# A change to a kernel

A Trainium2 kernel in raw Bass. Each change is traced through the code before it is run; then its result is given, and at the end why.

## The inputs

From the reference program:

~~~python
kernel_name = 'mk_vit_tower_d1_tok_img256_r4_ccaee5'
~~~

The reference program's inputs, by name, type and shape:

~~~text
x: float32 [4, 64, 56, 56]
L0_tok_w1: float32 [192, 64]
L0_tok_b1: float32 [192]
L0_tok_w2: float32 [64, 64]
L0_tok_b2: float32 [64]
L0_tok_pos_emb: float32 [7, 7]
L0_attn_Wq: float32 [64, 64]
L0_attn_Wk: float32 [64, 64]
L0_attn_Wv: float32 [64, 64]
L0_ffn_Wr: float32 [64, 8]
L0_ffn_br: float32 [8]
L0_ffn_W1: float32 [8, 64, 128]
L0_ffn_b1: float32 [8, 128]
L0_ffn_W2: float32 [8, 128, 64]
L0_ffn_b2: float32 [8, 64]
L0_ffn_gamma: float32 [64]
L0_ffn_beta: float32 [64]
~~~

## The kernel

This version passes the check below. Parts that the changes do not touch are left out, as marked.

~~~python
import math
import numpy as np
import concourse.bass as bass
from concourse import mybir
from contextlib import ExitStack
F32 = mybir.dt.float32
F16 = mybir.dt.float16
BF16 = mybir.dt.bfloat16
I32 = mybir.dt.int32
LOW = F16
ALU = mybir.AluOpType
ACT = mybir.ActivationFunctionType
AX = mybir.AxisListType
B, C, HT = 4, 64, 56
WS, NH = 4, 8
WT = WS * WS
NTOK = HT * HT
NW = HT // WS
NPAIR = NW * NW // 2
TILES = -(-NTOK // 128)
UT = 5
UPB = TILES // UT
UNITS = B * UPB
UP = UT * 4
UC = UP * WT
UTOK = UT * 128
HF = UTOK // 2
NE, NF = 8, 128
EPS = 1e-5
RW = HT + 2
RAWW = 6 + HT * RW + 2
KC = 512
NKC = 3
UPRIGHT = 12
REST = NTOK - 128 * UPRIGHT - KC * NKC
CAPACITY = float(math.ceil(B * NTOK * 1.25 / NE))
HEAD_ROWS = 20
C_ID, C_REP, C_HEAD, C_EDGE = 0, 128, 256, 264
C_RANK = C_EDGE + TILES * WT
C_DIAG = C_RANK + NE
C_END = C_DIAG + B
def constants():
    p = np.arange(128)
    c = np.zeros((128, C_END), np.float32)
    c[:, C_ID:C_ID + 128] = np.eye(128)
    m = np.arange(32)
    for j in range(4):
        c[:, C_REP + 32 * j:C_REP + 32 * j + 32] = (p[:, None] // 64 == m[None] // WT) & (p[:, None] % 64 // WT == j) & (p[:, None] % WT == m[None] % WT)
    c[:, C_HEAD:C_HEAD + NH] = p[:, None] % NH == np.arange(NH)[None]
    half = WS // 2
    edge = np.zeros((128, TILES, WT), np.float32)
    for t in range(TILES):
        for q in range(128):
            pair = 4 * t + q // 32
            if pair >= NPAIR:
                continue
            wi, wj = pair // (NW // 2), 2 * (pair % (NW // 2)) + q % 32 // 16
            qi, qj = q % WT // WS, q % WS
            for k in range(WT):
                ki, kj = k // WS, k % WS
                if (wi == NW - 1 and (qi >= half) != (ki >= half)) or (wj == NW - 1 and (qj >= half) != (kj >= half)):
                    edge[q, t, k] = -1e30
    c[:, C_EDGE:C_EDGE + TILES * WT] = edge.reshape(128, -1)
    c[:, C_RANK:C_RANK + NE] = NE - np.arange(NE)[None]
    c[:, C_DIAG:C_DIAG + B] = p[:, None] == np.arange(B)[None]
    return c
W_Q, W_K, W_V, W_O, W_BV, W_B2, W_POS, W_BQ, W_BK = 0, 128, 256, 384, 512, 576, 640, 656, 657
W_END = 658
def vit_tower(nc, x, wts, Wq, Wk, Wv, Wr, br, W1, b1_t, W2, fb2, gamma, beta, cst, out, tok):
    ctx = ExitStack()
    with ctx:
        def sb(name, shape, dt=F32):
            return ctx.enter_context(nc.sbuf_tensor(name, shape, dt))
        def sem(name):
            return ctx.enter_context(nc.semaphore(name))
        two = ctx.enter_context(nc.psum_tensor("banks34", [128, 1024], F32))
        bank = [two[:, 512 * (i - 3):512 * (i - 3) + 512] if i in (3, 4) else ctx.enter_context(nc.psum_tensor(f"bank{i}", [128, 512], F32)) for i in range(8)]
# ... lines 78 to 82 left out
        cs = sb("cs", [128, C_END])
        id16 = sb("id16", [128, 128], F16)
        bias = sb("bias", [128, TILES, WT])
# ... lines 86 to 94 left out
        ident = cs[:, C_ID:C_ID + 128]
        scr = sb("scr", [128, 22300])
        at = [0]
        def cut(n, dt=F32):
            words = n if dt in (F32, I32) else -(-n // 2)
            a = scr[:, at[0]:at[0] + words]
            at[0] += words
            assert at[0] <= 22300, at[0]
            return a if dt == F32 else a.bitcast(dt)
# ... lines 104 to 120 left out
        GROUP = 5
        NP = 2 * GROUP
        GROUPS = TILES // GROUP
        p32 = [cut(UTOK) for _ in range(NP)]
# ... lines 125 to 132 left out
        xt3 = [cut(384) for _ in range(2)]
        hs = [[cut(UTOK) for _ in range(2)] for _ in range(2)]
        y1 = cut(UT * C)
        yo = [cut(UT * C).rearrange("p (t c) -> p t c", c=C) for _ in range(2)]
        y2 = [cut(UT * C) for _ in range(2)]
        w2f = ln_q[:, 0:C]
        wd = cut(NE * (NF + 2 * C)).rearrange("p (e c) -> p e c", e=NE)
        w1d, w2d = wd[:, :, 0:NF], wd[:, :, NF:NF + 2 * C]
        b1d = cut(NE)
        pick = [cut(128) for _ in range(NE)]
        pick1 = [p32[e // 5][:, 128 * (e % 5):128 * (e % 5) + 128] for e in range(NE)]
        gelu1 = cut(1)
        gate = cut(2 * B)
        acc3t = cut(B)
        rt = cut(160)
        cf = cut(2 * B * NE * 2)
        ln_s3 = [ln_s, cut(6 * UT)]
        ln_c3 = [ln_c[:, :], cut(UT * C)]
        w1s = cut(B * 2 * NF).rearrange("p (n f) -> p n f", f=NF)
        w2s = cut(B * 2 * C).rearrange("p (n c) -> p n c", c=C)
        b1s = cut(B * 2)
        b2s = cut(B * C).rearrange("p (b c) -> p b c", c=C)
        wq2, wk2, wv2 = (sb(n, [64, 128]) for n in ("wq2", "wk2", "wv2"))
        an = sb("an", [128, 128])
# ... lines 157 to 162 left out
        ones = sb("ones", [128, 128])
        S = {n: sem(n) for n in (
            "consts_loaded",
            "win_weights_loaded",
            "glob_weights_loaded",
            "expert_weights_loaded",
            "band_ordered",
            "vector_chain",
            "scalar_chain",
# ... lines 172 to 218 left out
            "router_step_tensor",
            "logits_shifted",
            "router_exp_ready",
            "diagonal_ready",
            "diagonal_ready_vector",
            "expert_added",
            "gelu_loaded",
            "first_weights_ready",
            "second_weights_ready",
            "hidden_sums_ready",
            "hidden_ready",
# ... lines 230 to 241 left out
            def __init__(self, eng, name):
                self.eng, self.sem, self.n = eng, S[name], 0
            def __call__(self, ins, lag=0, meanwhile=None):
                self.n += 1
                ins.then_inc(self.sem, 1)
                if meanwhile:
                    meanwhile()
                if self.n > lag:
                    self.eng.wait_ge(self.sem, self.n - lag)
        def halves(ap):
            return ap.rearrange("p (n q) -> p n q", q=WT)
        def bc(ap, shape):
            return ap.to_broadcast(shape)
        def tk(ap, c=C):
            return ap.rearrange("p (t c) -> p t c", c=c)
        def unit_tiles(u):
            return slice(u * UT, u * UT + UT)
        PAIRS = UT * NKC
# ... lines 260 to 293 left out
        WRITES = {"E": 2, "M": 2, "L": 1, "Q": 1, "T": 1, "F": 1, "V": 0}
        WRITE_NS = {"E": 272, "M": 108, "L": 160, "Q": 410, "T": 350, "F": 550}
        READ_NS = {"E": 425, "M": 607, "L": 420, "Q": 900, "T": 450, "F": 1400}
# ... lines 297 to 318 left out
        STAGES = 6
        def unit_of(it, stage):
            u = it - stage
            return u if 0 <= u < UNITS else None
        def bands_needed(u):
            b, s_ = u // UPB, u % UPB
            return NW * b + min(NW, -(-UP * (s_ + 1) // (NW // 2)))
        def band_rows(u):
            s_ = u % UPB
            return list(range(8 * UT * s_ // NW, min(NW, 8 * UT * (s_ + 1) // NW)))
        def band(b, a_):
            return (out[b].rearrange("(a i b j) c -> a b i (j c)", a=NW, i=WS, b=NW)[a_],
                    tok[b].rearrange("(n i j) c -> n i (j c)", i=WS, j=WS)[a_ * NW:(a_ + 1) * NW])
        def out_bank(kind, i, n, part=0):
            return bank[bank_of[kind, i, n, part]]
        SIDES = ((0, 2), (1, 3, 4))
        SIDE_AT = (0, 256)
        def hidden_at(i):
            side = next(z for z in range(2) if i in SIDES[z])
            return SIDE_AT[side] + 128 * SIDES[side].index(i)
        def chosen(n):
            return bank[7 if n == 1 else 1]
        @block.sync
        def _(sp):
            def load_x(b):
                head = HEAD_ROWS if b == 0 else 0
                image = []
                for hf in range(2):
                    off = 4 * (1 - hf)
                    image.append(raw[b % 2][64 * hf:64 * hf + 64, off:off + HT * RW].rearrange("p (r c) -> p r c", c=RW))
                    if head:
                        sp.dma_start(image[hf][:, 0:head, 0:HT], x[b, :, 2:2 + head, :]).then_inc(S["image_head_loaded"], 16)
                for hf, im in enumerate(image):
                    sp.dma_start(im[:, head:HT - 2, 0:HT], x[b, :, 2 + head:HT, :]).then_inc(S[f"image_loaded{b % 2}"], 16)
                    sp.dma_start(im[:, HT - 2:HT, 0:HT], x[b, :, 0:2, :]).then_inc(S[f"image_loaded{b % 2}"], 16)
            sp.dma_start(wt[:, :], wts).then_inc(S["win_weights_loaded"], 16)
            load_x(0)
            load_x(1)
            for d, s in ((wq2, Wq), (wk2, Wk), (wv2, Wv)):
                for hf in range(2):
                    sp.dma_start(d[:, 64 * hf:64 * hf + 64], s).then_inc(S["glob_weights_loaded"], 16)
            sp.dma_start(wr[:, :], Wr).then_inc(S["glob_weights_loaded"], 16)
            sp.dma_start(brr[:, :], br.to_broadcast([B, NE])).then_inc(S["glob_weights_loaded"], 16)
            sp.dma_start(gar[:, :], gamma.to_broadcast([128, C])).then_inc(S["glob_weights_loaded"], 16)
            sp.dma_start(ber[:, :], beta.to_broadcast([128, C])).then_inc(S["glob_weights_loaded"], 16)
            for b in range(2, B):
                sp.wait_ge(S["band_ordered"], NW * (b - 1))
                load_x(b)
            sp.wait_ge(S["window_phase_done"], 1)
            for hf in range(2):
                sp.dma_start(w1d[64 * hf:64 * hf + 64], W1.rearrange("e d f -> d e f")).then_inc(S["expert_weights_loaded"], 16)
            sp.dma_start(w2d[:, :, 0:C], W2.rearrange("e f d -> f e d")).then_inc(S["expert_weights_loaded"], 16)
            sp.dma_start(b1d, b1_t).then_inc(S["expert_weights_loaded"], 16)
            sp.dma_start(w2d[:, :, C:2 * C], fb2.rearrange("(o e) d -> o e d", o=1).to_broadcast([128, NE, C])).then_inc(S["expert_weights_loaded"], 16)
            def bands(u):
                sp.wait_ge(S[f"tokens_out{u % 2}"], 16 * (u // 2 + 1))
                for a_ in band_rows(u)[0::2 if u == UNITS - 1 else 1]:
                    dst, src = band(u // UPB, a_)
                    sp.dma_start(dst, src).then_inc(S["out_stored"], 16)
            for u in range(UNITS):
                sp.wait_ge(S["out_ready"], u + 1)
                dst = tok[u // UPB].rearrange("(t p) c -> p t c", p=128)[:, u % UPB * UT:u % UPB * UT + UT, :]
                sp.dma_start(dst, yo[u % 2]).then_inc(S[f"tokens_out{u % 2}"], 16)
                if u >= 1:
                    bands(u - 1)
            bands(UNITS - 1)
            sp.wait_ge(S["out_stored"], 16 * B * NW)
# ... lines 386 to 388 left out
        def _(g):
# ... lines 390 to 415 left out
            def s_shift(u):
                g.wait_ge(S["scores_max_ready"], 2 * u + 2)
                s = s1.rearrange("p (n k) -> p n k", k=WT)
                g.tensor_tensor(s, s, bc(mx.rearrange("p (n o) -> p n o", o=1), [128, UT * NH, WT]), ALU.subtract).then_inc(S["scores_shifted"], 1)
                g.wait_ge(S["scores_shifted"], u + 1)
            def p_norm(u):
                g.wait_ge(S["win_exp_ready"], 2 * u + 2)
                g.tensor_tensor(pn.rearrange("p (n k) -> p n k", k=WT), pn.rearrange("p (n k) -> p n k", k=WT),
                                bc(rden.rearrange("p (n o) -> p n o", o=1), [128, UT * NH, WT]), ALU.mult).then_inc(S["win_probs_ready"], 1)
                g.wait_ge(S["win_probs_ready"], u + 1)
            def root(n, stats):
                var, y = (stats[:, k * UT:(k + 1) * UT] for k in (3, 4))
                g.wait_ge(S["variance_ready"], n + 1)
                g.tensor_tensor(y, var, nhalf[:, :], ALU.pow).then_inc(S["root_ready"], 1)
# ... lines 430 to 459 left out
            def add_beta(i):
                g.wait_ge(S["expert_input_ready"], i + 1)
                hu = h[:, unit_tiles(i), :]
                ch(g.tensor_tensor(hu, hu, bc(ber[:, :].rearrange("p (o c) -> p o c", o=1), [128, UT, C]), ALU.add))
# ... lines 464 to 471 left out
            def out_rest(u):
# ... lines 473 to 475 left out
                if u >= 2:
                    g.wait_ge(S[f"tokens_out{u % 2}"], 16 * (u // 2))
                g.tensor_tensor(yo[u % 2], y3, h[:, unit_tiles(u), :], ALU.add).then_inc(S["out_ready"], 1)
                g.wait_ge(S["out_ready"], u + 1)
            def add_second_bias(u):
                g.wait_ge(S["expert_input_transposed"], u + 1)
                g.wait_ge(S["second_weights_ready"], 2 * (u // UPB) + 2)
                x3u = x3[:, unit_tiles(u), :]
                g.tensor_tensor(x3u, x3u, bc(b2s[:, u // UPB, :].rearrange("p (o c) -> p o c", o=1), [128, UT, C]), ALU.add).then_inc(S["residual_biased"], 1)
            add_second_bias(0)
            add_second_bias(1)
# ... lines 487 to 494 left out
        def _(a):
# ... lines 496 to 500 left out
            def out_t_copy(u):
                a.wait_ge(S["win_out_transposed"], u + 1)
                if u >= 1:
                    a.wait_ge(S["projection_ready"], u)
                a.activation(ots, bank[7][:, 0:384], ACT.Copy).then_inc(S["win_out_t_copied"], 1)
# ... lines 506 to 513 left out
            def probs_t_copy(u):
                a.wait_ge(S["probs_transposed"], u + 1)
                if u >= 1:
                    a.wait_ge(S["win_out_ready"], u)
                a.activation(pts.rearrange("p n (w k) -> p n w k", k=WT)[:, :, 0::2, :],
                             two[:, 0:UTOK].rearrange("p (n w k) -> p n w k", w=2, k=WT), ACT.Copy).then_inc(S["probs_t_copied"], 1)
            def bias_keys(u):
                a.wait_ge(S["keys_projected"], u + 1)
                if u >= 1:
                    a.wait_ge(S["key_head_masked"], 8 * u)
                a.activation(kk, bank[1][:, 0:UC], ACT.Identity, bias=bkc).then_inc(S["keys_biased"], 1)
            def win_exp(u):
                a.wait_ge(S["scores_shifted"], u + 1)
                if u >= 1:
                    a.wait_ge(S["probs_transposed"], u)
                a.activation(pn, s1, ACT.Exp).then_inc(S["win_exp_ready"], 1)
            def tokens_t_copy(u):
                a.wait_ge(S["tokens_transposed"], u + 1)
                a.activation(xt[:, u * UTOK:(u + 1) * UTOK], bank[2][:, :].bitcast(F16)[:, 0:UTOK], ACT.Copy).then_inc(S["tokens_t_copied"], 1)
            def out_copy(u):
                a.wait_ge(S["win_out_ready"], u + 1)
                if u >= 1:
                    a.wait_ge(S["win_out_transposed"], u)
                a.activation(o[:, 0:UT * C], bank[0][:, 0:UT * C], ACT.Copy).then_inc(S["win_out_picked"], 1)
# ... lines 538 to 554 left out
            def q_high(i, hf):
                if i >= 3 and hf == 0:
                    a.wait_ge(S["energies_ready"], 2 * TILES * (i - 2))
                a.wait_ge(S["job_computed"], job_of["Q", i, hf, 0] + 1)
                a.activation(qh[i % 3][:, HF * hf:HF * hf + HF], out_bank("Q", i, hf)[:, 0:HF], ACT.Copy).then_inc(S["query_high"], 1)
            def unnorm(i):
                a.wait_ge(S["step_added"], (i + 1) * TILES)
                if i >= 1:
                    a.wait_ge(S["job_computed"], job_of["F", i - 1, 0, 0] + 1)
                for hf in range(2):
                    r = slice(64 * hf, 64 * hf + 64)
                    a.activation(un[r, HF * hf:HF * hf + HF], bank[4][r, 0:HF], ACT.Copy).then_inc(S["sums_copied"], 1)
            def exponentials(i, k):
                g = i * TILES + k
                if k == 0 and i >= 1:
                    unnorm(i - 1)
                if g >= NP:
                    a.wait_ge(S["step_added"], g - NP + 1)
                for hf in range(2):
                    a.wait_ge(S["energies_ready"], 2 * g + hf + 1)
                    a.activation(p32[g % NP][:, HF * hf:HF * hf + HF], out_bank("E", i, k, hf)[:, 0:HF], ACT.Exp, scale=sc[:, 1:2]).then_inc(S["exp_ready"], 1)
            for kind, i, n in global_work:
                if kind == "Q":
                    q_high(i, n)
                elif kind == "E":
                    exponentials(i, n)
            unnorm(UNITS - 1)
            def pick_expert(n, e0, e1):
                for e in range(e0, e1):
                    m = n * NE + e
                    if m >= 2 * NE:
                        a.wait_ge(S["expert_added"], m - NE + 1)
                    a.activation(pick[e], ident, ACT.Copy, scale=cf[:, m:m + 1]).then_inc(S["diagonal_ready"], 1)
            for j, (src, dst, n) in enumerate(((3, 4, NE), (3, 4, NE), (17, 18, 2))):
                a.wait_ge(S["logits_shifted"], j + 1)
                a.activation(rt[0:B, 8 * dst:8 * dst + n], rt[0:B, 8 * src:8 * src + n], ACT.Exp).then_inc(S["router_exp_ready"], 1)
            a.activation(gelu1, nhalf[:, 0:1], ACT.Gelu).then_inc(S["gelu_loaded"], 1)
            a.wait_ge(S["router_step_vector"], 4)
            pick_expert(0, 0, NE)
            for u in range(UNITS):
                a.wait_ge(S["expert_input_transposed"], u + 1)
                if u >= 2:
                    a.wait_ge(S["hidden_sums_ready"], 4 * (u - 1))
                a.activation(xt3[u % 2], bank[0][:, 0:384], ACT.Copy).then_inc(S["expert_input_t_copied"], 1)
                if u >= 2:
                    a.wait_ge(S["expert_out_ready"], u - 1)
                if u % UPB == 0:
                    a.wait_ge(S["first_weights_ready"], 2 * (u // UPB) + 2)
                for k in range(2):
                    for side in range(2):
                        n = 2 * k + side
                        a.wait_ge(S["hidden_sums_ready"], 4 * u + n + 1)
                        bk_ = 2 * (u // UPB) + k
                        c0, w = SIDE_AT[side], 128 * len(SIDES[side])
                        a.activation(hs[u % 2][k][:, c0:c0 + w], bank[2 + n][:, 0:w], ACT.Gelu, bias=b1s[:, bk_:bk_ + 1])\
                            .then_inc(S["hidden_ready"], 1)
                r = u % UPB
                if u // UPB + 1 < B and r < 4:
                    pick_expert(2 * (u // UPB) + 2 + r // 2, 4 * (r % 2), 4 * (r % 2) + 4)
            a.wait_ge(S[f"tokens_out{(UNITS - 1) % 2}"], 16 * ((UNITS - 1) // 2 + 1))
            for a_ in band_rows(UNITS - 1)[1::2]:
                dst, src = band(B - 1, a_)
                a.dma_start(dst, src).then_inc(S["out_stored"], 16)
        @block.tensor
        def _(t):
# ... lines 620 to 623 left out
            def keys(u):
                if u >= 1:
                    t.wait_ge(S["keys_biased"], u)
                t.matmul(bank[1][:, 0:UC], wkb, xw[:, u * UC:(u + 1) * UC], start=True, stop=True).then_inc(S["keys_projected"], 1)
            def queries(u):
                if u >= 3:
                    t.wait_ge(S["win_out_picked"], u - 2)
                t.matmul(bank[0][:, 0:UC], wqb, xw[:, u * UC:(u + 1) * UC], start=True, stop=True).then_inc(S["queries_projected"], 1)
# ... lines 632 to 664 left out
            def probs_turn(u):
                t.wait_ge(S["win_probs_ready"], u + 1)
                t.wait_ge(S["values_placed"], 4 * min(u + 2, UNITS))
                for i in range(UT):
                    l = t.transpose(bank[3 + i // 4][:, i % 4 * 128:i % 4 * 128 + 128], pn[:, i * 128:i * 128 + 128], ident)
                l.then_inc(S["probs_transposed"], 1)
# ... lines 671 to 690 left out
            def project(u):
                t.wait_ge(S["win_out_t_copied"], u + 1)
                for j in range(3):
                    l = t.matmul(bank[7][:, 128 * j:128 * j + 128], ots[:, 128 * j:128 * j + 128], w2b, start=True, stop=True)
                l.then_inc(S["projection_ready"], 1)
# ... lines 696 to 730 left out
            def q_proj(i, hf):
                bk_ = freed("Q", i, hf)
                c0 = i * UTOK + hf * HF
                for j in range(3):
                    l = t.matmul(bk_[:, 0:HF], a3[:, j, :], xt[:, c0:c0 + HF], start=j == 0, stop=j == 2)
                l.then_inc(S["job_computed"], 1)
# ... lines 737 to 745 left out
            def q_max_rest(i):
                bk_ = freed("L", i, 0)
                c0 = (i // UPB * TILES + UPRIGHT) * 128 + NKC * KC
                for tt in range(UT):
                    l = t.matmul(bk_[:, REST * tt:REST * tt + REST], qh[i % 3][64:128, tt * 128:tt * 128 + 128], xt[64:128, c0:c0 + REST], start=True, stop=True)
                l.then_inc(S["job_computed"], 1)
# ... lines 752 to 764 left out
            def finish(i):
                t.wait_ge(S["sums_copied"], 2 * i + 2)
                bk_ = freed("F", i, 0)
                for j in range(UT):
                    l = t.matmul(bk_[:, 66 * j:66 * j + 66], un[:, 128 * j:128 * j + 128], wvx[:, :], start=True, stop=True)
                l.then_inc(S["job_computed"], 1)
# ... lines 771 to 803 left out
            def keep_warm(bk_, n):
                for _ in range(n):
                    t.matmul(bk_[:, 0:HF], xt[:, 0:128], xt[:, 0:HF], start=True, stop=True)
# ... lines 807 to 810 left out
            for i in range(TILES):
# ... lines 812 to 814 left out
                l = t.matmul(bank[4][0:64, 383 + B:384 + B], x3[:, (B - 1) * TILES + i, :], ones[:, 0:1], start=i == 0, stop=i == TILES - 1)
            l.then_inc(S["router_step_tensor"], 1)
            t.wait_ge(S["router_step_vector"], 1)
            t.matmul(bank[6][0:B, 16:16 + NE], acc3t[0:64, :], wr[:, :], start=True, stop=True).then_inc(S["router_step_tensor"], 1)
            keep_warm(bank[2], 8)
            t.wait_ge(S["router_step_vector"], 2)
            t.matmul(bank[6][0:B, 32:32 + NE], ones[0:B, 0:B], rt[0:B, 0:NE], start=True, stop=True).then_inc(S["router_step_tensor"], 1)
            keep_warm(bank[2], 36)
            t.wait_ge(S["router_step_vector"], 3)
            t.matmul(bank[6][:, 64:64 + 4 * B * NE], ones[0:B, :], cf[0:B, :], start=True, stop=True).then_inc(S["router_step_tensor"], 1)
            def select(n, e0, e1):
                if n >= 2 and e0 == 0:
                    t.wait_ge(S["second_weights_ready"], n)
                for e in range(e0, e1):
                    if n == 1:
                        t.wait_ge(S["diagonal_ready_vector"], e + 1)
                    else:
                        t.wait_ge(S["diagonal_ready"], (n * NE if n == 0 else (n - 1) * NE) + e + 1)
                    t.matmul(chosen(n)[:, 0:NF + 2 * C], (pick1 if n == 1 else pick)[e], wd[:, e, :], start=e == 0, stop=e == NE - 1)\
                        .then_inc(S["expert_added"], 1)
            def second(u):
                if u >= 2:
                    t.wait_ge(S["expert_out_read"], u - 1)
                if u % UPB == 0:
                    t.wait_ge(S["second_weights_ready"], 2 * (u // UPB) + 2)
                t.wait_ge(S["hidden_ready"], 4 * u + 4)
                for i in range(UT):
                    for k in range(2):
                        l = t.matmul(bank[6 + u % 2][:, C * i:C * i + C], hs[u % 2][k][:, hidden_at(i):hidden_at(i) + 128],
                                     w2s[:, 2 * (u // UPB) + k, :], start=k == 0, stop=k == 1)
                l.then_inc(S["expert_out_ready"], 1)
            def turn(u):
                if u >= 1:
                    t.wait_ge(S["expert_input_t_copied"], u)
                for j, i in enumerate((0, 2, 3)):
                    pair = x3[:, u * UT + i:u * UT + i + 2, :].rearrange("p t c -> p (t c)")
                    l = t.transpose(bank[0][:, 128 * j:128 * j + 128], pair, ident)
                l.then_inc(S["expert_input_transposed"], 1)
            turn(0)
            t.wait_ge(S["expert_weights_loaded"], 16 * 5)
            select(0, 0, NE)
            select(1, 0, NE)
            for u in range(UNITS):
                if u + 1 < UNITS:
                    turn(u + 1)
                t.wait_ge(S["expert_input_t_copied"], u + 1)
                if u % UPB == 0:
                    t.wait_ge(S["first_weights_ready"], 2 * (u // UPB) + 2)
                for k in range(2):
                    for side in range(2):
                        n = 2 * k + side
                        if u >= 1:
                            t.wait_ge(S["hidden_ready"], 4 * (u - 1) + n + 1)
                        r, w = slice(64 * side, 64 * side + 64), 128 * len(SIDES[side])
                        t.matmul(bank[2 + n][:, 0:w], w1s[r, 2 * (u // UPB) + k, :], xt3[u % 2][r, 0:w], start=True, stop=True).then_inc(S["hidden_sums_ready"], 1)
                r = u % UPB
                if u // UPB + 1 < B and r >= 1:
                    select(2 * (u // UPB) + 2 + (r - 1) // 2, 4 * ((r - 1) % 2), 4 * ((r - 1) % 2) + 4)
                if u >= 1:
                    second(u - 1)
                else:
                    keep_warm(bank[6], 10)
            second(UNITS - 1)
        @block.vector
        def _(v_):
            v = v_
            ch = Chain(v, "vector_chain")
            NORM = 6
# ... lines 883 to 906 left out
            def split(src, dst, n):
                ch(v.tensor_copy(dst[:, :, 0:n], src[:, :, 0:n]))
                return v.tensor_tensor(dst[:, :, C:C + n], src[:, :, 0:n], dst[:, :, 0:n], ALU.subtract)
# ... lines 910 to 945 left out
            def score_max(u, part):
                v.wait_ge(S["vector_chain"], part)
                v.wait_ge(S["scores_max_ready"], 2 * u + 1)
                v.tensor_reduce(mx, s1.rearrange("p (n k) -> p n k", k=WT), AX.X, ALU.max).then_inc(S["scores_max_ready"], 1)
            def residual(u):
                v.wait_ge(S["projection_ready"], u + 1)
                hu = h[:, unit_tiles(u), :]
                v.tensor_tensor(hu, bank[7][:, 0:UT * C].rearrange("p (t c) -> p t c", c=C),
                                bc(b2r.rearrange("p (o c) -> p o c", o=1), [128, UT, C]), ALU.add).then_inc(S["residual_ready"], 1)
# ... lines 955 to 964 left out
            def head_key(u, hh):
                v.tensor_scalar(km[:, :, hh, :], halves(kk), cs[:, C_HEAD + hh:C_HEAD + hh + 1], None, ALU.mult).then_inc(S["key_head_masked"], 1)
# ... lines 967 to 1025 left out
            def q_low(i, hf):
                v.wait_ge(S["query_high"], 2 * i + hf + 1)
                c = slice(HF * hf, HF * hf + HF)
                v.tensor_tensor(ql[i % 3][:, c], out_bank("Q", i, hf)[:, 0:HF], qh[i % 3][:, c], ALU.subtract).then_inc(S["job_used"], 1)
            def k_max(i, n, side):
                v.wait_ge(S["job_computed"], job_of["M", i, n, side] + 1)
                if n == 0 and side == 0 and i >= 2:
                    v.wait_ge(S["maxima_ready"], i - 1)
                k = 2 * (n % NKC) + side
                v.tensor_reduce(mxk[i % 2][:, n // NKC, k:k + 1], out_bank("M", i, n, side)[:, 0:KC], AX.X, ALU.max).then_inc(S["job_used"], 1)
            def k_max_rest(i):
                v.wait_ge(S["job_computed"], job_of["L", i, 0, 0] + 1)
                v.tensor_reduce(mxk[i % 2][:, :, 2 * NKC:2 * NKC + 1], out_bank("L", i, 0)[:, 0:UT * REST].rearrange("p (t k) -> p t k", k=REST), AX.X, ALU.max)\
                    .then_inc(S["job_used"], 1)
            def q_shift(i, n):
                v.wait_ge(S["job_computed"], job_of["T", i, n, 0] + 1)
                c = slice(HF * n, HF * n + HF)
                v.tensor_tensor(qh[i % 3][32:64, c], out_bank("T", i, n)[32:64, 0:HF], qh[i % 3][32:64, c], ALU.add).then_inc(S["job_used"], 1)
# ... lines 1044 to 1060 left out
            def close_norm(i, j):
                norm_stage(UNITS + i, j, h[:, unit_tiles(i), :], x3[:, unit_tiles(i), :], i % UPB == UPB - 1, S["expert_input_ready"])
            def image_sums(b):
                v.wait_ge(S["expert_input_ready"], (b + 1) * UPB)
                ch(v.tensor_reduce(acc3[:, b, :], x3[:, b * TILES:(b + 1) * TILES, :].rearrange("p t c -> p c t"), AX.X, ALU.add))
# ... lines 1066 to 1088 left out
            v.wait_ge(S["router_step_tensor"], 1)
            v.tensor_scalar(acc3t[0:64, :], bank[4][0:64, 384:384 + B], 1.0 / NTOK, None, ALU.mult).then_inc(S["router_step_vector"], 1)
            v.wait_ge(S["router_step_tensor"], 2)
            R = lambda j, n=NE: rt[0:B, 8 * j:8 * j + n]
            ch(v.tensor_tensor(R(1), bank[6][0:B, 16:16 + NE], brr[:, :], ALU.add))
            def softmax(src, dst, k):
# ... lines 1095 to 1099 left out
                return v.tensor_scalar(dst, R(4), R(6, 1), None, ALU.mult)
            softmax(R(1), R(0), 1).then_inc(S["router_step_vector"], 1)
            v.wait_ge(S["router_step_tensor"], 3)
            ch(v.reciprocal(R(7), bank[6][0:B, 32:32 + NE]))
            ch(v.tensor_scalar(R(9), R(7), CAPACITY / NTOK, 1.0, ALU.mult, ALU.min))
# ... lines 1105 to 1108 left out
            for k in range(2):
                hot = R(12 + k)
                ch(v.scalar_tensor_tensor(R(14), R(1), R(10)[:, k:k + 1], rank, ALU.is_equal, ALU.mult))
                ch(v.tensor_reduce(R(15, 1), R(14), AX.X, ALU.max))
                ch(v.tensor_scalar(hot, rank, R(15, 1), None, ALU.is_equal))
                if k == 0:
                    ch(v.scalar_tensor_tensor(R(1), hot, -2.0, R(1), ALU.mult, ALU.add))
            v.tensor_scalar(R(17, 2), R(10)[:, 0:2], R(10)[:, 0:1], None, ALU.subtract).then_inc(S["logits_shifted"], 1)
            v.wait_ge(S["router_exp_ready"], 3)
            ch(v.tensor_reduce(R(5, 1), R(18, 2), AX.X, ALU.add))
            ch(v.reciprocal(R(6, 1), R(5, 1)))
            ch(v.tensor_scalar(R(19, 2), R(18, 2), R(6, 1), None, ALU.mult))
            hot2 = rt[0:B, 8 * 12:8 * 14]
            gated = rt[0:B, 8 * 14:8 * 16]
            ch(v.tensor_tensor(gated.rearrange("p (k e) -> p k e", k=2), hot2.rearrange("p (k e) -> p k e", k=2),
                               bc(R(19, 2).rearrange("p (k o) -> p k o", o=1), [B, 2, NE]), ALU.mult))
            cf4 = cf[0:B, :].rearrange("p (z b n) -> p z b n", z=2, b=B)
            diag = bc(cs[0:B, C_DIAG:C_DIAG + B].rearrange("p (b o) -> p b o", o=1), [B, B, 2 * NE])
            for z, part in enumerate((hot2, gated)):
                l = v.tensor_tensor(cf4[:, z], bc(part.rearrange("p (o n) -> p o n", o=1), [B, B, 2 * NE]), diag, ALU.mult)
                if z == 0:
                    ch(l)
                else:
                    l.then_inc(S["router_step_vector"], 1)
            v.wait_ge(S["router_step_tensor"], 4)
            v.tensor_copy(cf[:, :], bank[6][:, 64:64 + 4 * B * NE]).then_inc(S["router_step_vector"], 1)
            v.wait_ge(S["router_step_vector"], 4)
            cz = cf[:, :].rearrange("p (z n e) -> p z n e", z=2, e=NE)
            v.wait_ge(S["step_added"], UNITS * TILES)
            for e in range(NE):
                v.tensor_scalar(pick1[e], ident, cf[:, NE + e:NE + e + 1], None, ALU.mult).then_inc(S["diagonal_ready_vector"], 1)
            v.wait_ge(S["expert_weights_loaded"], 16 * 5)
            ch(v.tensor_reduce(gate, cz[:, 1], AX.X, ALU.add), 1)
            picked = w2f.rearrange("p (n e) -> p n e", e=NE)
            ch(v.tensor_tensor(picked, cz[:, 0], bc(b1d.rearrange("p (o e) -> p o e", o=1), [128, 2 * B, NE]), ALU.mult))
            ch(v.tensor_reduce(b1s, picked, AX.X, ALU.add))
            def choose(n):
                v.wait_ge(S["expert_added"], NE * n + NE)
                b2_ = b2s[:, n // 2, :]
                w1p, w2p, b2p, gt = chosen(n)[:, 0:128], chosen(n)[:, 128:192], chosen(n)[:, 192:256], gate[:, n:n + 1]
                v.tensor_copy(w1s[:, n, :], w1p).then_inc(S["first_weights_ready"], 1)
                if n % 2 == 0:
                    ch(v.tensor_scalar(b2_, b2p, gt, None, ALU.mult))
                else:
                    ch(v.scalar_tensor_tensor(b2_, b2p, gt, b2_, ALU.mult, ALU.add))
                v.wait_ge(S["first_weights_ready"], n + 1)
                v.tensor_scalar(w2s[:, n, :], w2p, gt, None, ALU.mult).then_inc(S["second_weights_ready"], 1)
            choose(0)
            choose(1)
            def norm_tail(u):
                y = ln_s3[u % 2][:, 4 * UT:5 * UT]
                v.wait_ge(S["root_ready"], 2 * UNITS + u + 1)
                if u >= 2:
                    v.wait_ge(S["out_ready"], u - 1)
                v.tensor_tensor(tk(y2[u % 2]), tk(ln_c3[u % 2]), bc(y.rearrange("p (t o) -> p t o", o=1), [128, UT, C]), ALU.mult)\
                    .then_inc(S["out_normed"], 1)
            for u in range(UNITS):
                r = u % UPB
                if u // UPB + 1 < B and r in (1, 3):
                    choose(2 * (u // UPB) + 2 + r // 2)
                v.wait_ge(S["expert_out_ready"], u + 1)
                v.wait_ge(S["residual_biased"], u + 1)
                y3 = tk(y1)
# ... lines 1172 to 1182 left out
                ch(v.tensor_reduce(q, q3, AX.X, ALU.add))
                v.tensor_scalar(var, q, 1.0 / C, EPS, ALU.mult, ALU.add).then_inc(S["variance_ready"], 1)
            norm_tail(UNITS - 1)
_W = ["x", "wts", "Wq", "Wk", "Wv", "Wr", "br", "W1", "b1_t", "W2", "fb2", "gamma", "beta", "cst"]
def kernel(**i):
    import concourse.bacc as bacc
    from concourse.bass_utils import run_bass_kernel_spmd as run
    a = {k: np.asarray(v) for k, v in i.items()}
    w1 = a["L0_tok_w1"].reshape(C, 3, C)
    b1 = a["L0_tok_b1"].reshape(C, 3)
    he = np.arange(C).reshape(C // NH, NH).T.reshape(-1)
    wts = np.zeros((128, W_END), a["x"].dtype)
    for hf in range(2):
        r = slice(64 * hf, 64 * hf + 64)
        for c, m in ((W_Q, w1[:, 0]), (W_K, w1[:, 1]), (W_O, a["L0_tok_w2"])):
            wts[r, c + 64 * hf:c + 64 * hf + 64] = m.T
        wts[r, W_BQ], wts[r, W_BK] = b1[:, 0], b1[:, 1]
        heads = w1[he, 2].T.reshape(C, 4, 2, 8)
        for odd in range(2):
            wts[r, W_V + 64 * odd + 32 * hf:W_V + 64 * odd + 32 * hf + 32] = heads[:, :, odd].reshape(C, 32)
            wts[64 * odd:64 * odd + 64, W_BV + 32 * hf:W_BV + 32 * hf + 32] = b1[he, 2].reshape(4, 2, 8)[:, odd].reshape(32)
    wts[:, W_B2:W_B2 + C] = a["L0_tok_b2"]
    for q in range(WT):
        wts[q::WT, W_POS:W_POS + WT] = a["L0_tok_pos_emb"][3 - q // WS:7 - q // WS, 3 - q % WS:7 - q % WS].reshape(-1)
    given = {
        "x": a["x"], "wts": wts, "Wq": a["L0_attn_Wq"], "Wk": a["L0_attn_Wk"], "Wv": a["L0_attn_Wv"],
        "Wr": a["L0_ffn_Wr"], "br": a["L0_ffn_br"].reshape(1, NE), "W1": a["L0_ffn_W1"], "b1_t": a["L0_ffn_b1"].T, "W2": a["L0_ffn_W2"],
        "fb2": a["L0_ffn_b2"], "gamma": a["L0_ffn_gamma"].reshape(1, C), "beta": a["L0_ffn_beta"].reshape(1, C), "cst": constants(),
    }
    nc = bacc.Bacc("TRN2", target_bir_lowering=False, num_devices=1)
    arrays, args = {}, []
    for name in _W:
        arrays[f"in_{name}"] = np.ascontiguousarray(given[name])
        args.append(nc.dram_tensor(f"in_{name}", arrays[f"in_{name}"].shape, mybir.dt.from_np(arrays[f"in_{name}"].dtype), kind="ExternalInput").ap())
    args.append(nc.dram_tensor("out", (B, NTOK, C), F32, kind="ExternalOutput").ap())
    args.append(nc.dram_tensor("tokens", (B, TILES * 128, C), F32, kind="Internal").ap())
    vit_tower(nc, *args)
    r = run(nc, [arrays], core_ids=[0])
    return r.results[0]["out"]
~~~

## The check

Each version is built for the chip and then run in the instruction-level simulator with its race detector on. The run must end, and the outputs must be finite and agree with the reference within bounds. A version can fail by a data race, a semaphore race, a deadlock, NaN or inf, wrong values, a read of memory that it has not written, or a refusal by the build. The simulator fills memory that was never written with NaN and refuses most reads of bytes that still belong to an earlier tile.

## Change 1, to the kernel above

~~~diff
--- before.py
+++ after.py
@@ -66,7 +66,9 @@
     return c
 W_Q, W_K, W_V, W_O, W_BV, W_B2, W_POS, W_BQ, W_BK = 0, 128, 256, 384, 512, 576, 640, 656, 657
 W_END = 658
-def vit_tower(nc, x, wts, Wq, Wk, Wv, Wr, br, W1, b1_t, W2, fb2, gamma, beta, cst, out, tok):
+X_W1, X_W2, X_B2, X_B1 = 0, NF, NF + C, NF + 2 * C
+X_END = NF + 2 * C + 1
+def vit_tower(nc, x, wts, Wq, Wk, Wv, Wr, br, experts, gamma, beta, cst, out, tok):
     ctx = ExitStack()
     with ctx:
         def sb(name, shape, dt=F32):
@@ -136,21 +138,16 @@
         yo = [cut(UT * C).rearrange("p (t c) -> p t c", c=C) for _ in range(2)]
         y2 = [cut(UT * C) for _ in range(2)]
         w2f = ln_q[:, 0:C]
-        wd = cut(NE * (NF + 2 * C)).rearrange("p (e c) -> p e c", e=NE)
-        w1d, w2d = wd[:, :, 0:NF], wd[:, :, NF:NF + 2 * C]
-        b1d = cut(NE)
-        pick = [cut(128) for _ in range(NE)]
-        pick1 = [p32[e // 5][:, 128 * (e % 5):128 * (e % 5) + 128] for e in range(NE)]
+        chosen = cut(2 * B * X_END).rearrange("p (n c) -> p n c", c=X_END)
+        chosen_at = sb("chosen_at", [B, 2], I32)
         gelu1 = cut(1)
         gate = cut(2 * B)
         acc3t = cut(B)
         rt = cut(160)
-        cf = cut(2 * B * NE * 2)
+        gates = cut(2 * B)
         ln_s3 = [ln_s, cut(6 * UT)]
         ln_c3 = [ln_c[:, :], cut(UT * C)]
-        w1s = cut(B * 2 * NF).rearrange("p (n f) -> p n f", f=NF)
         w2s = cut(B * 2 * C).rearrange("p (n c) -> p n c", c=C)
-        b1s = cut(B * 2)
         b2s = cut(B * C).rearrange("p (b c) -> p b c", c=C)
         wq2, wk2, wv2 = (sb(n, [64, 128]) for n in ("wq2", "wk2", "wv2"))
         an = sb("an", [128, 128])
@@ -165,7 +162,8 @@
             "consts_loaded",
             "win_weights_loaded",
             "glob_weights_loaded",
-            "expert_weights_loaded",
+            "expert_loaded0", "expert_loaded1", "expert_loaded2", "expert_loaded3",
+            "expert_chosen",
             "band_ordered",
             "vector_chain",
             "scalar_chain",
@@ -219,11 +217,7 @@
             "router_step_tensor",
             "logits_shifted",
             "router_exp_ready",
-            "diagonal_ready",
-            "diagonal_ready_vector",
-            "expert_added",
             "gelu_loaded",
-            "first_weights_ready",
             "second_weights_ready",
             "hidden_sums_ready",
             "hidden_ready",
@@ -336,8 +330,6 @@
         def hidden_at(i):
             side = next(z for z in range(2) if i in SIDES[z])
             return SIDE_AT[side] + 128 * SIDES[side].index(i)
-        def chosen(n):
-            return bank[7 if n == 1 else 1]
         @block.sync
         def _(sp):
             def load_x(b):
@@ -365,11 +357,11 @@
                 sp.wait_ge(S["band_ordered"], NW * (b - 1))
                 load_x(b)
             sp.wait_ge(S["window_phase_done"], 1)
-            for hf in range(2):
-                sp.dma_start(w1d[64 * hf:64 * hf + 64], W1.rearrange("e d f -> d e f")).then_inc(S["expert_weights_loaded"], 16)
-            sp.dma_start(w2d[:, :, 0:C], W2.rearrange("e f d -> f e d")).then_inc(S["expert_weights_loaded"], 16)
-            sp.dma_start(b1d, b1_t).then_inc(S["expert_weights_loaded"], 16)
-            sp.dma_start(w2d[:, :, C:2 * C], fb2.rearrange("(o e) d -> o e d", o=1).to_broadcast([128, NE, C])).then_inc(S["expert_weights_loaded"], 16)
+            sp.wait_ge(S["expert_chosen"], 2)
+            for b in range(B):
+                for k in range(2):
+                    e = sp.value_load(chosen_at[b:b + 1, k:k + 1], min_val=0, max_val=NE - 1)
+                    sp.dma_start(chosen[:, 2 * b + k, :], experts[bass.ds(e, 1)].rearrange("e p c -> p (e c)")).then_inc(S[f"expert_loaded{b}"], 16)
             def bands(u):
                 sp.wait_ge(S[f"tokens_out{u % 2}"], 16 * (u // 2 + 1))
                 for a_ in band_rows(u)[0::2 if u == UNITS - 1 else 1]:
@@ -479,7 +471,7 @@
                 g.wait_ge(S["out_ready"], u + 1)
             def add_second_bias(u):
                 g.wait_ge(S["expert_input_transposed"], u + 1)
-                g.wait_ge(S["second_weights_ready"], 2 * (u // UPB) + 2)
+                g.wait_ge(S["second_weights_ready"], 3 * (u // UPB) + 3)
                 x3u = x3[:, unit_tiles(u), :]
                 g.tensor_tensor(x3u, x3u, bc(b2s[:, u // UPB, :].rearrange("p (o c) -> p o c", o=1), [128, UT, C]), ALU.add).then_inc(S["residual_biased"], 1)
             add_second_bias(0)
@@ -579,18 +571,10 @@
                 elif kind == "E":
                     exponentials(i, n)
             unnorm(UNITS - 1)
-            def pick_expert(n, e0, e1):
-                for e in range(e0, e1):
-                    m = n * NE + e
-                    if m >= 2 * NE:
-                        a.wait_ge(S["expert_added"], m - NE + 1)
-                    a.activation(pick[e], ident, ACT.Copy, scale=cf[:, m:m + 1]).then_inc(S["diagonal_ready"], 1)
             for j, (src, dst, n) in enumerate(((3, 4, NE), (3, 4, NE), (17, 18, 2))):
                 a.wait_ge(S["logits_shifted"], j + 1)
                 a.activation(rt[0:B, 8 * dst:8 * dst + n], rt[0:B, 8 * src:8 * src + n], ACT.Exp).then_inc(S["router_exp_ready"], 1)
             a.activation(gelu1, nhalf[:, 0:1], ACT.Gelu).then_inc(S["gelu_loaded"], 1)
-            a.wait_ge(S["router_step_vector"], 4)
-            pick_expert(0, 0, NE)
             for u in range(UNITS):
                 a.wait_ge(S["expert_input_transposed"], u + 1)
                 if u >= 2:
@@ -598,19 +582,14 @@
                 a.activation(xt3[u % 2], bank[0][:, 0:384], ACT.Copy).then_inc(S["expert_input_t_copied"], 1)
                 if u >= 2:
                     a.wait_ge(S["expert_out_ready"], u - 1)
-                if u % UPB == 0:
-                    a.wait_ge(S["first_weights_ready"], 2 * (u // UPB) + 2)
                 for k in range(2):
                     for side in range(2):
                         n = 2 * k + side
                         a.wait_ge(S["hidden_sums_ready"], 4 * u + n + 1)
                         bk_ = 2 * (u // UPB) + k
                         c0, w = SIDE_AT[side], 128 * len(SIDES[side])
-                        a.activation(hs[u % 2][k][:, c0:c0 + w], bank[2 + n][:, 0:w], ACT.Gelu, bias=b1s[:, bk_:bk_ + 1])\
+                        a.activation(hs[u % 2][k][:, c0:c0 + w], bank[2 + n][:, 0:w], ACT.Gelu, bias=chosen[:, bk_, X_B1:X_B1 + 1])\
                             .then_inc(S["hidden_ready"], 1)
-                r = u % UPB
-                if u // UPB + 1 < B and r < 4:
-                    pick_expert(2 * (u // UPB) + 2 + r // 2, 4 * (r % 2), 4 * (r % 2) + 4)
             a.wait_ge(S[f"tokens_out{(UNITS - 1) % 2}"], 16 * ((UNITS - 1) // 2 + 1))
             for a_ in band_rows(UNITS - 1)[1::2]:
                 dst, src = band(B - 1, a_)
@@ -821,22 +800,12 @@
             t.matmul(bank[6][0:B, 32:32 + NE], ones[0:B, 0:B], rt[0:B, 0:NE], start=True, stop=True).then_inc(S["router_step_tensor"], 1)
             keep_warm(bank[2], 36)
             t.wait_ge(S["router_step_vector"], 3)
-            t.matmul(bank[6][:, 64:64 + 4 * B * NE], ones[0:B, :], cf[0:B, :], start=True, stop=True).then_inc(S["router_step_tensor"], 1)
-            def select(n, e0, e1):
-                if n >= 2 and e0 == 0:
-                    t.wait_ge(S["second_weights_ready"], n)
-                for e in range(e0, e1):
-                    if n == 1:
-                        t.wait_ge(S["diagonal_ready_vector"], e + 1)
-                    else:
-                        t.wait_ge(S["diagonal_ready"], (n * NE if n == 0 else (n - 1) * NE) + e + 1)
-                    t.matmul(chosen(n)[:, 0:NF + 2 * C], (pick1 if n == 1 else pick)[e], wd[:, e, :], start=e == 0, stop=e == NE - 1)\
-                        .then_inc(S["expert_added"], 1)
+            t.matmul(bank[6][:, 64:64 + 2 * B], ones[0:B, :], gates[0:B, :], start=True, stop=True).then_inc(S["router_step_tensor"], 1)
             def second(u):
                 if u >= 2:
                     t.wait_ge(S["expert_out_read"], u - 1)
                 if u % UPB == 0:
-                    t.wait_ge(S["second_weights_ready"], 2 * (u // UPB) + 2)
+                    t.wait_ge(S["second_weights_ready"], 3 * (u // UPB) + 3)
                 t.wait_ge(S["hidden_ready"], 4 * u + 4)
                 for i in range(UT):
                     for k in range(2):
@@ -851,29 +820,23 @@
                     l = t.transpose(bank[0][:, 128 * j:128 * j + 128], pair, ident)
                 l.then_inc(S["expert_input_transposed"], 1)
             turn(0)
-            t.wait_ge(S["expert_weights_loaded"], 16 * 5)
-            select(0, 0, NE)
-            select(1, 0, NE)
             for u in range(UNITS):
                 if u + 1 < UNITS:
                     turn(u + 1)
                 t.wait_ge(S["expert_input_t_copied"], u + 1)
                 if u % UPB == 0:
-                    t.wait_ge(S["first_weights_ready"], 2 * (u // UPB) + 2)
+                    t.wait_ge(S[f"expert_loaded{u // UPB}"], 32)
                 for k in range(2):
                     for side in range(2):
                         n = 2 * k + side
                         if u >= 1:
                             t.wait_ge(S["hidden_ready"], 4 * (u - 1) + n + 1)
                         r, w = slice(64 * side, 64 * side + 64), 128 * len(SIDES[side])
-                        t.matmul(bank[2 + n][:, 0:w], w1s[r, 2 * (u // UPB) + k, :], xt3[u % 2][r, 0:w], start=True, stop=True).then_inc(S["hidden_sums_ready"], 1)
-                r = u % UPB
-                if u // UPB + 1 < B and r >= 1:
-                    select(2 * (u // UPB) + 2 + (r - 1) // 2, 4 * ((r - 1) % 2), 4 * ((r - 1) % 2) + 4)
+                        t.matmul(bank[2 + n][:, 0:w], chosen[r, 2 * (u // UPB) + k, X_W1:X_W1 + NF], xt3[u % 2][r, 0:w], start=True, stop=True).then_inc(S["hidden_sums_ready"], 1)
                 if u >= 1:
                     second(u - 1)
                 else:
-                    keep_warm(bank[6], 10)
+                    keep_warm(bank[5], 10)
             second(UNITS - 1)
         @block.vector
         def _(v_):
@@ -1110,51 +1073,33 @@
                 hot = R(12 + k)
                 ch(v.scalar_tensor_tensor(R(14), R(1), R(10)[:, k:k + 1], rank, ALU.is_equal, ALU.mult))
                 ch(v.tensor_reduce(R(15, 1), R(14), AX.X, ALU.max))
-                ch(v.tensor_scalar(hot, rank, R(15, 1), None, ALU.is_equal))
+                v.tensor_scalar(chosen_at[:, k:k + 1], R(15, 1), -1.0, float(NE), ALU.mult, ALU.add).then_inc(S["expert_chosen"], 1)
                 if k == 0:
+                    ch(v.tensor_scalar(hot, rank, R(15, 1), None, ALU.is_equal))
                     ch(v.scalar_tensor_tensor(R(1), hot, -2.0, R(1), ALU.mult, ALU.add))
             v.tensor_scalar(R(17, 2), R(10)[:, 0:2], R(10)[:, 0:1], None, ALU.subtract).then_inc(S["logits_shifted"], 1)
             v.wait_ge(S["router_exp_ready"], 3)
             ch(v.tensor_reduce(R(5, 1), R(18, 2), AX.X, ALU.add))
             ch(v.reciprocal(R(6, 1), R(5, 1)))
             ch(v.tensor_scalar(R(19, 2), R(18, 2), R(6, 1), None, ALU.mult))
-            hot2 = rt[0:B, 8 * 12:8 * 14]
-            gated = rt[0:B, 8 * 14:8 * 16]
-            ch(v.tensor_tensor(gated.rearrange("p (k e) -> p k e", k=2), hot2.rearrange("p (k e) -> p k e", k=2),
-                               bc(R(19, 2).rearrange("p (k o) -> p k o", o=1), [B, 2, NE]), ALU.mult))
-            cf4 = cf[0:B, :].rearrange("p (z b n) -> p z b n", z=2, b=B)
-            diag = bc(cs[0:B, C_DIAG:C_DIAG + B].rearrange("p (b o) -> p b o", o=1), [B, B, 2 * NE])
-            for z, part in enumerate((hot2, gated)):
-                l = v.tensor_tensor(cf4[:, z], bc(part.rearrange("p (o n) -> p o n", o=1), [B, B, 2 * NE]), diag, ALU.mult)
-                if z == 0:
-                    ch(l)
-                else:
-                    l.then_inc(S["router_step_vector"], 1)
+            diag = bc(cs[0:B, C_DIAG:C_DIAG + B].rearrange("p (b o) -> p b o", o=1), [B, B, 2])
+            v.tensor_tensor(gates[0:B, :].rearrange("p (b k) -> p b k", k=2), bc(R(19, 2).rearrange("p (o k) -> p o k", o=1), [B, B, 2]), diag, ALU.mult)\
+                .then_inc(S["router_step_vector"], 1)
             v.wait_ge(S["router_step_tensor"], 4)
-            v.tensor_copy(cf[:, :], bank[6][:, 64:64 + 4 * B * NE]).then_inc(S["router_step_vector"], 1)
-            v.wait_ge(S["router_step_vector"], 4)
-            cz = cf[:, :].rearrange("p (z n e) -> p z n e", z=2, e=NE)
-            v.wait_ge(S["step_added"], UNITS * TILES)
-            for e in range(NE):
-                v.tensor_scalar(pick1[e], ident, cf[:, NE + e:NE + e + 1], None, ALU.mult).then_inc(S["diagonal_ready_vector"], 1)
-            v.wait_ge(S["expert_weights_loaded"], 16 * 5)
-            ch(v.tensor_reduce(gate, cz[:, 1], AX.X, ALU.add), 1)
-            picked = w2f.rearrange("p (n e) -> p n e", e=NE)
-            ch(v.tensor_tensor(picked, cz[:, 0], bc(b1d.rearrange("p (o e) -> p o e", o=1), [128, 2 * B, NE]), ALU.mult))
-            ch(v.tensor_reduce(b1s, picked, AX.X, ALU.add))
-            def choose(n):
-                v.wait_ge(S["expert_added"], NE * n + NE)
-                b2_ = b2s[:, n // 2, :]
-                w1p, w2p, b2p, gt = chosen(n)[:, 0:128], chosen(n)[:, 128:192], chosen(n)[:, 192:256], gate[:, n:n + 1]
-                v.tensor_copy(w1s[:, n, :], w1p).then_inc(S["first_weights_ready"], 1)
-                if n % 2 == 0:
-                    ch(v.tensor_scalar(b2_, b2p, gt, None, ALU.mult))
-                else:
-                    ch(v.scalar_tensor_tensor(b2_, b2p, gt, b2_, ALU.mult, ALU.add))
-                v.wait_ge(S["first_weights_ready"], n + 1)
-                v.tensor_scalar(w2s[:, n, :], w2p, gt, None, ALU.mult).then_inc(S["second_weights_ready"], 1)
-            choose(0)
-            choose(1)
+            ch(v.tensor_copy(gate, bank[6][:, 64:64 + 2 * B]))
+            def weigh(b):
+                v.wait_ge(S[f"expert_loaded{b}"], 32)
+                b2_ = b2s[:, b, :]
+                for k in range(2):
+                    n = 2 * b + k
+                    gt = gate[:, n:n + 1]
+                    b2p = chosen[:, n, X_B2:X_B2 + C]
+                    if k == 0:
+                        ch(v.tensor_scalar(b2_, b2p, gt, None, ALU.mult))
+                    else:
+                        v.scalar_tensor_tensor(b2_, b2p, gt, b2_, ALU.mult, ALU.add).then_inc(S["second_weights_ready"], 1)
+                    v.tensor_scalar(w2s[:, n, :], chosen[:, n, X_W2:X_W2 + C], gt, None, ALU.mult).then_inc(S["second_weights_ready"], 1)
+            weigh(0)
             def norm_tail(u):
                 y = ln_s3[u % 2][:, 4 * UT:5 * UT]
                 v.wait_ge(S["root_ready"], 2 * UNITS + u + 1)
@@ -1163,9 +1108,8 @@
                 v.tensor_tensor(tk(y2[u % 2]), tk(ln_c3[u % 2]), bc(y.rearrange("p (t o) -> p t o", o=1), [128, UT, C]), ALU.mult)\
                     .then_inc(S["out_normed"], 1)
             for u in range(UNITS):
-                r = u % UPB
-                if u // UPB + 1 < B and r in (1, 3):
-                    choose(2 * (u // UPB) + 2 + r // 2)
+                if u // UPB + 1 < B and u % UPB == 2:
+                    weigh(u // UPB + 1)
                 v.wait_ge(S["expert_out_ready"], u + 1)
                 v.wait_ge(S["residual_biased"], u + 1)
                 y3 = tk(y1)
@@ -1183,7 +1127,7 @@
                 ch(v.tensor_reduce(q, q3, AX.X, ALU.add))
                 v.tensor_scalar(var, q, 1.0 / C, EPS, ALU.mult, ALU.add).then_inc(S["variance_ready"], 1)
             norm_tail(UNITS - 1)
-_W = ["x", "wts", "Wq", "Wk", "Wv", "Wr", "br", "W1", "b1_t", "W2", "fb2", "gamma", "beta", "cst"]
+_W = ["x", "wts", "Wq", "Wk", "Wv", "Wr", "br", "experts", "gamma", "beta", "cst"]
 def kernel(**i):
     import concourse.bacc as bacc
     from concourse.bass_utils import run_bass_kernel_spmd as run
@@ -1204,10 +1148,15 @@
     wts[:, W_B2:W_B2 + C] = a["L0_tok_b2"]
     for q in range(WT):
         wts[q::WT, W_POS:W_POS + WT] = a["L0_tok_pos_emb"][3 - q // WS:7 - q // WS, 3 - q % WS:7 - q % WS].reshape(-1)
+    experts = np.zeros((NE, 128, X_END), a["x"].dtype)
+    for hf in range(2):
+        experts[:, 64 * hf:64 * hf + 64, X_W1:X_W1 + NF] = a["L0_ffn_W1"]
+    experts[:, :, X_W2:X_W2 + C] = a["L0_ffn_W2"]
+    experts[:, :, X_B2:X_B2 + C] = a["L0_ffn_b2"][:, None, :]
+    experts[:, :, X_B1] = a["L0_ffn_b1"]
     given = {
         "x": a["x"], "wts": wts, "Wq": a["L0_attn_Wq"], "Wk": a["L0_attn_Wk"], "Wv": a["L0_attn_Wv"],
-        "Wr": a["L0_ffn_Wr"], "br": a["L0_ffn_br"].reshape(1, NE), "W1": a["L0_ffn_W1"], "b1_t": a["L0_ffn_b1"].T, "W2": a["L0_ffn_W2"],
-        "fb2": a["L0_ffn_b2"], "gamma": a["L0_ffn_gamma"].reshape(1, C), "beta": a["L0_ffn_beta"].reshape(1, C), "cst": constants(),
+        "Wr": a["L0_ffn_Wr"], "br": a["L0_ffn_br"].reshape(1, NE), "experts": experts, "gamma": a["L0_ffn_gamma"].reshape(1, C), "beta": a["L0_ffn_beta"].reshape(1, C), "cst": constants(),
     }
     nc = bacc.Bacc("TRN2", target_bir_lowering=False, num_devices=1)
     arrays, args = {}, []
~~~

### Trace

1. The diff, in its order.
 - Constants X_W1=0, X_W2=128, X_B2=192, X_B1=256 and X_END=257. The signature takes `experts` in place of four tensors.
 - Scratch: `wd`, `b1d`, `pick`, `pick1`, `cf`, `w1s`, `b1s` go. `chosen` [128, 8, 257], `gates` (8 words) and a separate I32 `chosen_at` [4, 2] arrive.
 - Semaphores: five names leave, five arrive (`expert_loaded0..3`, `expert_chosen`). The function `chosen(n)` over banks 7 and 1 goes.
 - SP: waits `expert_chosen`, loads indices, issues eight dynamic DMAs.
 - GpSimd and PE: `second_weights_ready` thresholds become 3 per image.
 - ScalarE: `pick_expert` and two waits go; the Gelu bias comes from `chosen`.
 - PE: the gate matmul narrows to 8 columns of bank 6; `select` goes; hidden matmuls read `chosen`; `keep_warm` at u=0 moves from bank 6 to bank 5.
 - VectorE: writes `chosen_at` and `gates`, copies `gate`, and `weigh(b)` replaces `choose(n)`.
 - Host: builds `experts` (8, 128, 257).

2. Signature and host. `_W` lists x, wts, Wq, Wk, Wv, Wr, br, experts, gamma, beta, cst, which is the order of the parameters before `out, tok`. The packed columns are 0:128 W1 on both halves, 128:192 W2, 192:256 b2 and 256 b1. Their sum is 257, so the layout closes.

3. Space. Removed words: 2048+8+1024+128+1024+8 = 4240. Added words: 2056+8 = 2064. The scratch shrinks, and the assert in `cut` is not threatened.

4. Index values. `rank` holds 8-e, the reduce takes the maximum over tied experts, so R(15,1)=8-e. `chosen_at = R15 * -1.0 + 8.0` = e, from 0 to 7, exact in fp32 and written as I32. Partition b holds image b, and `value_load(chosen_at[b:b+1, k:k+1])` reads that cell.
 Could SP read before the write? `expert_chosen` is incremented once for k=0 and once for k=1, and SP waits for 2. Both writes are covered.

5. The neighbour of the k=0 `chosen_at` instruction: it reads R(15,1), and the k=1 `tensor_reduce` rewrites R(15,1). Between them stand `ch(hot)`, `ch(R(1) update)` and `ch(R(14))`, each waited upon. None of those increments comes from the `chosen_at` instruction itself, but all are later on the same engine, and the Trainium skill's page on the PSUM buffer calls the VectorE queue strict FIFO. The Trainium skill does not say how a detector credits this same-engine read-then-write, so this stays a small doubt.
 The missing `hot` for k=1 has no remaining reader, since `hot2` is gone.

6. DMAs. For b=0, k=0 the destination is `chosen[:, 0, :]`, 128 by 257; the source `experts[ds(e,1)]` rearranged to p (e c) is also 128 by 257. The last is `chosen[:, 7, :]`. Each image has its own semaphore reaching 32, and PE and VectorE both wait for 32, the full count of two transfers. A partial count cannot satisfy it.
 `window_phase_done` is still waited before these writes, as for the old weights.

7. Gates. `gates[p, 2b+k] = R19[p,k] * diag[p,b]`. The ones matmul over 4 partitions gives column 2b+k = the gate of image b, choice k, on all partitions. It waits `router_step_vector` 3: `acc3t` 1, softmax 2, gates 3. VectorE waits `router_step_tensor` 4: sums 1, logits 2, denominator 3, gates 4. Nothing now waits for `router_step_vector` 4, and the increment to 4 is gone too.

8. `weigh(b)`. k=0: `b2_` through `ch` with a wait, then `w2s` (+1). k=1: `b2_` (+1), then `w2s` (+1). After b=0 the count is 3, after b=3 it is 12. `second` and `add_second_bias` ask 3b+3: 3, 6, 9, 12. `weigh(1)` runs at u=2 before that trip's waits on output. For UPB=5, image 1 starts at unit 5, so no cycle appears. `b2_` at k=1 reads a value that `ch` has waited for.

9. Removed waits. ScalarE's `first_weights_ready` wait protected `b1s`. Now PE waits `expert_loaded` before the hidden matmuls, and ScalarE waits `hidden_sums_ready`, so the bias column has landed. The removed `step_added` wait on VectorE protected `pick1` in `p32`, which is no longer written here.

10. Bank 6. `gate` is copied from bank 6 columns 64:72. Does `second(0)` overwrite it early? It waits `second_weights_ready` 3, which comes after `ch(v.tensor_copy(gate, ...))`, so no. Keeping `keep_warm(bank[6], 10)` would have lacked that order, since PE's hidden work waits on loads and on `expert_input_t_copied`, and neither comes after the `gate` copy.

11. The new target, bank 5. Who else uses it at u=0? The hidden matmuls write `bank[2 + n][:, 0:w]` with n = 2k+side: n=0 bank 2 (w=256), n=1 bank 3 (w=384), n=2 bank 4 (w=256), n=3 bank 5 (w=384). The n=3 matmul raises `hidden_sums_ready` to 4.
 ScalarE then runs `a.wait_ge(S["hidden_sums_ready"], 4*u + n + 1)`, which is 4 for n=3, and reads `bank[2 + n][:, 0:w]`, bank 5 columns 0:384, into `hs[0][1]`.

12. PE's next instructions at u=0 are the `else` branch: `keep_warm(bank[5], 10)`. Each is `t.matmul(bk_[:, 0:HF], xt[:, 0:128], xt[:, 0:HF], start=True, stop=True)` with HF = 320. They write bank 5 columns 0:320 on all 128 partitions, ten times.
 Is there a wait between? In `keep_warm` there is none, and the `hidden_ready` wait sits under `if u >= 1`, so it is skipped at u=0. The next one on bank 5 is at u=1, n=3, after the ten writes are issued. `turn(1)` and the copy wait precede the hidden matmuls and concern bank 0.
 Nothing orders the ScalarE Gelu read of columns 0:320 against these writes.

13. Consequence. The Trainium skill's page on PSUM states that a TensorE write and a ScalarE read of one bank and quadrant at once raise a collision, and that the hardware does not arbitrate. ScalarE also has to process n=0, 1 and 2 before n=3, so its bank 5 read falls among or after the warm-up writes. The values in tiles 1, 3 and most of 4 of unit 0 would then be wrong as well. The later trips u=1..19 take the `second` branch and do not meet this.

14. Other banks. Bank 7 and bank 1 lose `select`. `second(1)` uses bank 7 after `hidden_ready` and the weights wait. The bodies of `freed` and `norm_stage` are left out and are not needed for the finding.

15. Weighing. The bank 5 conflict is present on every schedule: a hidden result that ScalarE has still to read is overwritten with no wait. It is met in unit 0 of the expert phase, before any output value could be compared. Its value damage is secondary to the unordered access, and the doubt in step 5 is of the same class. The forecast is a data race on PSUM bank 5.

Verdict before the run: it fails with a data race (chance of passing: 3 in 100).

### Result

The version failed with a data race.

~~~text
PsumBankConflict: PSUM bank conflict (core 0): Activation READ(bank5) and the earlier PE WRITE(bank5) both use PSUM bank 5, partitions 0-31, and nothing orders them: the earlier instruction is PE instruction #6327 and engine Activation is only synchronized with PE instructions through #6317.
Prior Instruction I-13522 :  PE Matmult out=[dt.float32@bank5_set:[[512, 128], [1, 320]]] in=[dt.float16@xt_set:[[12800, 128], [1, 320]], dt.float16@xt_set:[[12800, 128], [1, 128]]] start_tensor_calc=True stop_tensor_calc=True tile_size=(128, 128) tile_position=(0, 0) 
Current Instruction I-4172 : ACT Activation wait:S[hidden_sums_ready]>=4 out=[dt.float32@scr_set+11184:[[22300, 128], [1, 384]]] in=[dt.float32@bank5_set:[[512, 128], [1, 384]], dt.float32@scr_set+14961:[[22300, 128], [1, 1]], 1, 0] func=ActivationFunctionType.Gelu  update:S[hidden_ready]++1
~~~

## Trying a fix

Step 12 found it: the message's earlier PE write, #6327 with 320 columns, is a `keep_warm(bank[5], 10)` matmul; the Activation reading 384 columns at `hidden_sums_ready` 4 is step 11's Gelu, synchronized only through #6317. The warm-up needs a bank without a pending reader; bank 1 lost `select`.

~~~diff
--- before.py
+++ after.py
@@ -837,5 +837,5 @@
                     second(u - 1)
                 else:
-                    keep_warm(bank[5], 10)
+                    keep_warm(bank[1], 10)
             second(UNITS - 1)
         @block.vector
~~~

With `select` gone, no printed expert-phase line reads bank 1. PE reaches the warm-up after `router_step_vector` 3 and `expert_input_t_copied` 1, so VectorE and ScalarE have passed their earlier uses. Bank 6 would race with the `gate` copy. The weights counts close at 3 per image. The remaining risk is a fault hidden by the first one, in the dynamic loads, the shifted scratch or an omitted line. Chance of passing: 86 in 100.

The patched version passed the check.

The run confirms that no order is missing once the ten matmuls write bank 1, and that the rest of the change passes; the patched version was not run on a chip. The patch cures the fault without an added wait and gives up no overlap or part of the change. By the printed lines `keep_warm(bank[7], 10)` would also do, since bank 7 is next used by PE itself in `second(1)`; no run tested it.

## Why change 1 failed

The rule comes from the message: accesses by two engines to one PSUM bank and quadrant need an order between them. In the passing kernel the warm-up wrote bank 6, outside the hidden matmuls' banks 2 to 5, and the last VectorE read of bank 6 before it came ahead of `first_weights_ready`, for which PE waited. A chip would be harmed (not run): a warm-up write that lands first replaces hidden sums.

The trace in hindsight. The forecast was right, and steps 11 and 12 decided it. Step 13 is false in "most of 4": columns 0:320 cover tiles 1 and 3 and columns 256:320 of tile 4, which is 64 of 128, or half. The doubt left open in step 5, `chosen_at` reading R(15,1) before the k=1 reduce rewrites it, is settled for the checker by the patched version, which keeps those lines and passes. The scratch reuse behind `window_phase_done` in step 6 rests on left-out lines, and the same pass supports it in the simulator.

To carry over. When a dummy warm-up matmul is moved to another PSUM bank, expand computed bank indices such as `bank[2 + n]` for that trip, and check that every read or write of the new bank by another engine is ordered before or after the warm-up writes, and that no result still to be read is overwritten.
